# A change to a kernel

A Trainium2 kernel in raw Bass. Each change is traced through the code before it is run; then its result is given, and at the end why.

## The inputs

From the reference program:

~~~python
kernel_name = 'mk_metaformer_d1_conv_nhwc512_r4_fe1062'
_drawn_inputs = setup_inputs
def setup_inputs(seed: int=0):
    np.random.seed(seed)
    _w = jnp.asarray
    def _rec_inputs():
        import jax
        import jax.numpy as jnp
        _gk = jax.random.key(seed)
        x = -0.000125 + 0.9999 * jax.random.normal(jax.random.fold_in(_gk, 1), (16, 16, 16, 128), jnp.float32)
        return x
    x = _rec_inputs()
    def _L0_conv_setup():
        import jax, jax.numpy as jnp
        import numpy as np
        B, H, W, C = (16, 16, 16, 128)
        DIM, VDIM = (64, 64)
        key = jax.random.key(seed)
        ks = jax.random.split(key, 5)
        s = 0.02
        return {'x': jax.random.normal(ks[0], (B, H, W, C), jnp.float32), 'Wq': jax.random.normal(ks[1], (C, DIM), jnp.float32) * s, 'bq': jnp.zeros((DIM,), jnp.float32), 'Wk': jax.random.normal(ks[2], (C, VDIM), jnp.float32) * s, 'bk': jnp.zeros((VDIM,), jnp.float32), 'Wv': jax.random.normal(ks[3], (C, VDIM), jnp.float32) * s, 'bv': jnp.zeros((VDIM,), jnp.float32), 'Wr': jax.random.normal(ks[4], (DIM, C), jnp.float32) * s, 'br': jnp.zeros((C,), jnp.float32)}
    _L0_conv_all = _L0_conv_setup()
    _L0_conv_in = {k: v for k, v in _L0_conv_all.items() if k in ('Wq', 'bq', 'Wk', 'bk', 'Wv', 'bv', 'Wr', 'br')}
    del _L0_conv_all
    def _L0_ffn_setup():
        import jax, jax.numpy as jnp
        import numpy as np
        NUM_EXPERTS = 8
        TOP_K = 2
        key = jax.random.key(seed)
        ks = jax.random.split(key, 6)
        B, S, D, F, E = (2, 512, 128, 384, NUM_EXPERTS)
        scale = 0.02
        return {'x': jax.random.normal(ks[0], (B, S, D), dtype=jnp.float32), 'Wg': jax.random.normal(ks[1], (D, E), dtype=jnp.float32) * scale, 'W1': jax.random.normal(ks[2], (E, D, F), dtype=jnp.float32) * scale, 'W2': jax.random.normal(ks[3], (E, F, D), dtype=jnp.float32) * scale, 'W3': jax.random.normal(ks[4], (E, D, F), dtype=jnp.float32) * scale, 'b3': jax.random.normal(ks[5], (E, F), dtype=jnp.float32) * scale}
    _L0_ffn_all = _L0_ffn_setup()
    _L0_ffn_in = {k: v for k, v in _L0_ffn_all.items() if k in ('Wg', 'W1', 'W2', 'W3', 'b3')}
    del _L0_ffn_all
    return {'x': x, 'L0_conv_Wq': _L0_conv_in['Wq'], 'L0_conv_bq': _L0_conv_in['bq'], 'L0_conv_Wk': _L0_conv_in['Wk'], 'L0_conv_bk': _L0_conv_in['bk'], 'L0_conv_Wv': _L0_conv_in['Wv'], 'L0_conv_bv': _L0_conv_in['bv'], 'L0_conv_Wr': _L0_conv_in['Wr'], 'L0_conv_br': _L0_conv_in['br'], 'L0_ffn_Wg': _L0_ffn_in['Wg'], 'L0_ffn_W1': _L0_ffn_in['W1'], 'L0_ffn_W2': _L0_ffn_in['W2'], 'L0_ffn_W3': _L0_ffn_in['W3'], 'L0_ffn_b3': _L0_ffn_in['b3']}
def setup_inputs(seed=0):
    import zlib
    import numpy as np
    out = dict(_drawn_inputs(seed))
    spreads = {'L0_conv_bq': (0.0, 0.8),
     'L0_conv_bk': (0.0, 0.8),
     'L0_conv_bv': (0.0, 0.8),
     'L0_conv_br': (0.0, 0.1)}
    factors = {'L0_conv_Wq': 8.0,
     'L0_conv_Wk': 8.0,
     'L0_conv_Wv': 8.0,
     'L0_conv_Wr': 8.0,
     'L0_ffn_Wg': 8.0,
     'L0_ffn_W1': 7.884,
     'L0_ffn_W2': 7.832,
     'L0_ffn_W3': 7.863,
     'L0_ffn_b3': 8.0}
    for name, (base, spread) in spreads.items():
        noise = np.random.default_rng([zlib.crc32(name.encode()), seed]).standard_normal(out[name].shape)
        drawn = base * np.exp(spread * noise) if base else spread * noise
        out[name] = jnp.asarray(drawn.astype(out[name].dtype))
    for name, factor in factors.items():
        out[name] = (out[name] * factor).astype(out[name].dtype)
    return out
~~~

## The kernel

This version passes the check below. Parts that the changes do not touch are left out, as marked.

~~~python
from contextlib import ExitStack
import concourse.bass as bass
from concourse import mybir
F32 = mybir.dt.float32
F32R = mybir.dt.float32r
BF16 = mybir.dt.bfloat16
I32 = mybir.dt.int32
U32 = mybir.dt.uint32
ALU = mybir.AluOpType
ACT = mybir.ActivationFunctionType
AX = mybir.AxisListType
P = 128
LN_C_EPS = 1e-6
LN_T_EPS = 1e-5
def ds(start, size):
    return slice(start, start + size) if isinstance(start, int) else bass.ds(start, size)
class Step:
    def __init__(self, pair, offset):
        self.pair, self.offset = pair, offset
        self.par = offset % 2
        self.half = pair + offset // 2
        self.n = pair * 2 + offset
    def shift(self, k):
        return Step(self.pair, self.offset + k)
class Slot:
    def __init__(self, n, ring, tiles):
        self.n, self.size, self.tiles = n, ring, tiles
        self.par = n % 2
        self.ring = n % ring
        self.round = n // ring
    def shift(self, k):
        return Slot(self.n + k, self.size, self.tiles)
    def has(self, k):
        return 0 <= self.n + k < self.tiles
def build(nc, x, Wq, bq, Wk, bk, Wv, bv, Wr, br, Wg, W1, W2, W3, b3, out):
    B, H, W, C = x.shape
# ... lines 37 to 40 left out
    E, _, F = W1.shape
    TPU = 4
    NU = NT // TPU
    IMG = H * W
    K = 2
    KF = F // P
    CE = C + E
    REGION = TOK + P
    NS = (K * TOK + E * (P - 1)) // P
    SPARE = NS - K * TOK // P
    LOADED_FIRST = 3
# ... lines 52 to 56 left out
    FIRST_STEP = 4
    FINAL = 38
    PHASES = ((2, 0, 16), (4, 16, 32), (6, 32, 48), (7, 48, NS))
    PADS_BEHIND = 47
    MOST = max(end - first for _, first, end in PHASES)
    ROW = P + 2
# ... lines 63 to 67 left out
    for unit, _, end in PHASES[:-1]:
# ... lines 69 to 73 left out
    with ExitStack() as ctx:
        def sb(name, shape, dt=F32):
            return ctx.enter_context(nc.sbuf_tensor(name, shape, dt))
        def sem(name):
            return ctx.enter_context(nc.semaphore(name))
        bank = [ctx.enter_context(nc.psum_tensor(f"bank{i}", [P, 512], F32)) for i in range(8)]
        ident = sb("ident", [P, P])
# ... lines 81 to 83 left out
        iota_ei = sb("iota_ei", [P, E], I32)
        region_i = sb("region_i", [P, E], I32)
        region = sb("region", [P, E])
        dest_ids = sb("dest_ids", [P, NT, K], I32)
# ... lines 88 to 96 stand in the diff
        bkv = sb("bkv", [P, 1])
        wq = sb("wq", [P, DIM])
        bq_col = sb("bq_col", [DIM, 1])
        wr = sb("wr", [DIM, CE])
# ... lines 101 to 114 left out
        w_up = sb("w_up", [P, E, 2, 2, F], F32R)
        x_all = sb("x_all", [P, NT, C])
        x1_all = x_all
# ... lines 118 to 124 left out
        shift = sb("shift", [P, 2, TPU])
# ... lines 126 to 136 left out
        row_buf = [sb(f"row_buf{i}", [P, TPU, K, ROW]) for i in range(2)]
# ... lines 138 to 143 left out
        chosen = sb("chosen", [P, K, TPU, E])
        member = sb("member", [P, TPU, E], BF16)
        member_sum = sb("member_sum", [P, E], BF16)
# ... lines 147 to 152 left out
        place = sb("place", [P, TPU, E])
        place_of = sb("place_of", [P, K * TPU, E])
        position = [sb(f"position{i}", [P, K * TPU], I32) for i in range(2)]
# ... lines 156 to 170 left out
        slot_expert = sb("slot_expert", [1, NS], I32)
# ... lines 172 to 180 left out
        act_rows = [sb(f"act_rows{i}", [P, F]) for i in range(2)]
# ... lines 182 to 184 left out
        w_raw = both[:, 0:E * 2 * F].rearrange("p (e j f) -> p e j f", e=E, j=2)
        ys = [sb(f"ys{i}", [P, P]) for i in range(RESULTS)]
        assert E * 2 * F <= NU * K * UC
        second = [both[:, (u * K + 1) * UC:(u * K + 1) * UC + F] for u in range(4)]
        silu_h = second[0:2]
        pool_consts = sem("pool_consts")
        dve_consts = sem("dve_consts")
        kv_in = sem("kv_in")
        small_in = sem("small_in")
# ... lines 194 to 201 stand in the diff
        wq_t_ps = sem("wq_t_ps")
        wq_t_sb = sem("wq_t_sb")
        wqr_ps = sem("wqr_ps")
# ... lines 205 to 209 left out
        proj_in = sem("proj_in")
# ... lines 211 to 243 left out
        rank_ps = sem("rank_ps")
# ... lines 245 to 254 left out
        place_steps = sem("place_steps")
# ... lines 256 to 263 left out
        table_ready = sem("table_ready")
# ... lines 265 to 272 left out
        g_ps = sem("g_ps")
# ... lines 274 to 280 left out
        y_in = [[sem(f"y_in{i}_{k}") for k in range(K)] for i in range(LAST_RING)]
# ... lines 282 to 284 left out
        POOL_CONSTS = 8
        RANK = 2 * CE
        COUNTS = 2 * CE
        EXPERT_LOADS = 16 * 2
        SCATTERS = K * TPU
        block = ctx.enter_context(nc.Block())
        def at_least(eng, semaphore, value):
            if not (isinstance(value, int) and value <= 0):
                eng.wait_ge(semaphore, value)
        def wait_in_front(eng, own, *waits):
            for semaphore, value in waits:
                eng.wait_ge(semaphore, value)
            eng.sem_inc(own, 1)
        def exists(u):
            return 0 <= u.n < NU
# ... lines 300 to 311 left out
        def slot_of_turn(i, k):
            n = TURNS.get(i.n, {}).get(k)
            return None if n is None else Slot(n, RING, NS)
# ... lines 315 to 318 left out
        def h_of(s):
            return bank[0 if spare(s) else 5][:, 0:F]
        def g_of(s):
            return bank[1 if spare(s) else 6][:, 0:F]
        def act_t_of(s):
            return bank[2 if spare(s) else 7][:, 0:F]
# ... lines 325 to 333 stand in the diff
        def pad_region(eng, e):
            n_rows = eng.value_load(count_i[0:1, e:e + 1], min_val=0, max_val=TOK)
            eng.dma_start(sorted_rows[ds(n_rows + e * REGION, P), :], pad_rows[:, e, :]).then_inc(pads_in, 16)
        @block.sync
        def _(sp):
            def load_x(u):
                at_least(sp, x_in[u.par], u.half * 16)
                sp.dma_start(x_all[:, ds(u.n * TPU, TPU), :].rearrange("p (b s) c -> p b (s c)", s=2),
                             x_tok[:, ds(u.n * 2, 2), :]).then_inc(x_in[u.par], 16)
            load_x(Step(0, 0))
            for dst, src in ((wkv[:, 0:VDIM], Wk), (wkv[:, VDIM:P], Wv),
                             (bkv[0:VDIM, :], bk.unsqueeze(1)), (bkv[VDIM:P, :], bv.unsqueeze(1))):
                sp.dma_start(dst, src).then_inc(kv_in, 16)
            for u in range(1, 4):
                load_x(Step(0, u))
# ... lines 349 to 355 stand in the diff
            load_experts_of(LOADED_FIRST, E, late_in)
# ... lines 357 to 362 stand in the diff
                sp.dma_start(sorted_rows[first:first + P, :], pad_rows[:, E + i, :]).then_inc(pads_in, 16)
            def load_rows(s):
                for p, (unit, first, _) in enumerate(PHASES):
                    if s.n == first:
                        if p == len(PHASES) - 1:
                            sp.wait_ge(pads_in, 16 * (E + SPARE))
                        sp.wait_ge(table_ready, p + 1)
                        wait_scattered(sp, Step(0, unit - 1))
                        wait_scattered(sp, Step(0, unit))
                at_least(sp, y_out[s.ring], s.round * 16)
                row = sp.value_load(slot_row[0:1, s.n:s.n + 1], min_val=0, max_val=E * REGION + (SPARE - 1) * P)
                sp.dma_start(xs[s.ring][:], sorted_rows[ds(row, P), :]).then_inc(xs_in[s.ring], 16)
            for n in range(NS):
                load_rows(Slot(n, RING, NS))
                if n == PADS_BEHIND:
                    sp.wait_ge(count_ready, 1)
# ... lines 379 to 388 left out
            sp.wait_ge(half_table, 1)
            for b in range(RING):
                count = sp.value_load(first_half[0:1, b:b + 1], min_val=16, max_val=16 * ((NS + RING - 1) // RING))
                wait_in_front(sp, waited_sp, (y_out[b], count))
            load_half(0)
            for b in range(RING):
                sp.wait_ge(y_out[b], 16 * ((NS - b + RING - 1) // RING))
            load_half(1)
        @block.tensor
        def _(pe):
            def transpose_wq():
                pe.wait_ge(proj_in, 16 * 3)
                nc.tensor.transpose(bank[7][0:DIM, 0:P], wq[:], ident[:]).then_inc(wq_t_ps, 1)
            def weights_product():
                pe.wait_ge(wq_t_sb, 1)
                pe.wait_ge(wr_logits_sb, 2)
                nc.tensor.matmul(bank[3][:, 0:CE], wq_t[:], wr[:], start=True, stop=True).then_inc(wqr_ps, 1)
                pe.wait_ge(bq_wide_ready, 1)
                nc.tensor.matmul(bank[3][:, CE:2 * CE], bq_wide[:], wr[:], start=True, stop=True).then_inc(wqr_ps, 1)
            def transpose_wr():
                nc.tensor.transpose(bank[3][0:C, 0:DIM], wr[:, 0:C], ident[0:DIM, 0:DIM]).then_inc(wr_t_ps, 1)
            def mean_of_wg():
                pe.wait_ge(small_in, 16 * 3)
                pe.wait_ge(dve_consts, 2)
# ... lines 413 to 421 left out
            def transpose_xn(u):
                pe.wait_ge(xn_ready, u.n + 1)
                at_least(pe, exp_done, u.n)
                for t in range(TPU):
                    last = nc.tensor.transpose(bank[0][:, t * P:(t + 1) * P], xn[u.par][:, t, :], ident[:])
                last.then_inc(xnt_ps, 1)
# ... lines 428 to 430 left out
            def transpose_probs(u):
                pe.wait_ge(probs_ready, u.n + 1)
                at_least(pe, mix_sb, u.n)
                at_least(pe, count_read, sum(unit + 1 < u.n for unit, _, _ in PHASES))
                for t in range(TPU):
                    last = nc.tensor.transpose(bank[1][:, t * VDIM:(t + 1) * VDIM],
                                               probs[u.par][0:VDIM, t // 2, (t % 2) * P:(t % 2 + 1) * P],
                                               ident[0:VDIM, 0:VDIM])
                last.then_inc(pk_ps, 1)
# ... lines 440 to 470 left out
            def logits_of_x(u):
                at_least(pe, x1_ready, u.n - 1)
                at_least(pe, x_logits_sb, u.n)
                for t in range(TPU):
                    last = nc.tensor.matmul(bank[2][:, RANK + t * E:RANK + (t + 1) * E],
                                            xn_t[:, t * P:(t + 1) * P], wg_mid[:], start=True, stop=True)
                last.then_inc(x_logits_ps, 1)
            def count_rows(p):
                pe.wait_ge(rows_ready, PHASES[p][0] + 1)
                pe.wait_ge(mix_sb, min(PHASES[p][0] + 2, NU))
                nc.tensor.matmul(bank[1][:, COUNTS:COUNTS + E], all_ones[:], seen[:],
                                 start=True, stop=True).then_inc(counts_ps, 1)
            def rank(u):
                pe.wait_ge(member_ready, u.n + 1)
                pe.wait_ge(x1_ready, u.n + 1)
                o = bank[3][:, RANK:RANK + TPU * E]
                nc.tensor.matmul(o, earlier[:], member[:].rearrange("p t e -> p (t e)"),
                                 start=True, stop=False)
                nc.tensor.matmul(o.rearrange("p (t e) -> p t e", e=E), all_ones[:],
                                 seen[:].unsqueeze(1).broadcast_to([P, TPU, E]), start=False, stop=False)
                for t in range(TPU - 1):
                    rest = TPU - 1 - t
                    last = nc.tensor.matmul(o[:, (t + 1) * E:TPU * E].rearrange("p (t e) -> p t e", e=E), all_ones[:],
# ... lines 494 to 508 stand in the diff
                                     all_ones[:].unsqueeze(1).broadcast_to([P, 4, P]), start=True, stop=True)
            def transpose_rows(s):
                if s.n == FINAL + 1:
                    pe.wait_ge(place_steps, 3 * NU)
                pe.wait_ge(xs_in[s.ring], 16 * s.round + 16)
                nc.tensor.transpose(rows_t_of(s), xs[s.ring][:, 0:P], ident[:]).then_inc(xst_ps, 1)
            def up(s, j, e):
# ... lines 516 to 519 left out
                nc.tensor.matmul(o, xs_hi[s.par][:], w[1], start=False, stop=True).then_inc((h_ps, g_ps)[j], 1)
# ... lines 521 to 543 left out
            experts = {}
            def load_experts(p):
                _, first, end = PHASES[p]
                pe.wait_ge(table_ready, p + 1)
                _, values = nc.values_load_multi_w_load_instructions(
                    slot_expert[0:1, first:end], engines=(mybir.EngineType.PE,), min_val=0, max_val=E - 1,
                    skip_runtime_bounds_check_because="VectorE clamps slot_expert to 0 .. E-1 when it writes it")
                for i in list(experts):
                    if i < first - 6:
                        del experts[i]
                for i, value in enumerate(values):
                    experts[first + i] = value
            def turn(s):
                if s is None:
                    return
                if s.n == -1:
                    pe.wait_ge(up_lo_ready, E)
                    pe.wait_ge(down_in, 16 * KF)
                if s.has(-2):
                    transpose_act(s.shift(-2))
                if s.has(-3):
                    down(s.shift(-3), experts[s.n - 3])
                if s.has(0):
                    pe.wait_ge(xs_lo_ready, s.n + 1)
                if s.has(1):
                    transpose_rows(s.shift(1))
                if s.has(0):
                    if s.n == FINAL + 1:
                        pe.wait_ge(exp_done, NU)
                        pe.wait_ge(count_read, len(PHASES))
                    up(s, 0, experts[s.n])
                    if 0 < s.n <= FINAL:
                        pe.wait_ge(act_ready, s.n)
# ... lines 577 to 636 stand in the diff
                    load_experts(len(PHASES) - 1)
                turn(Slot(n, RING, NS))
        @block.scalar
        def _(act):
            for dst, src in ((wq[:], Wq), (wr[:, 0:C], Wr), (bq_col[:], bq.unsqueeze(1))):
# ... lines 642 to 645 left out
            def copy_wq():
                act.wait_ge(wq_t_ps, 1)
                nc.scalar.activation(wq_t[:], bank[7][0:DIM, 0:P], ACT.Copy).then_inc(wq_t_sb, 1)
            def copy_products():
                act.wait_ge(wqr_ps, 2)
                nc.scalar.activation(wqr[:], bank[3][:, 0:CE], ACT.Copy).then_inc(wqr_sb, 1)
                nc.scalar.activation(bqr[:], bank[3][:, CE:2 * CE], ACT.Copy).then_inc(wqr_sb, 1)
            def copy_wr_t():
                act.wait_ge(wr_t_ps, 1)
                nc.scalar.activation(wr_t, bank[3][0:C, 0:DIM], ACT.Copy).then_inc(wr_t_sb, 1)
            def copy_logits_of_weights():
                act.wait_ge(wr_logits_ps, 2)
                nc.scalar.activation(wr[:, C:CE], bank[3][0:DIM, 2 * CE:2 * CE + E], ACT.Copy).then_inc(wr_logits_sb, 1)
                nc.scalar.activation(br_row[:, C:CE], bank[3][0:2, 2 * CE + E:2 * CE + 2 * E],
                                     ACT.Copy).then_inc(wr_logits_sb, 1)
            def round_br():
                act.wait_ge(small_in, 16 * 3)
                act.wait_ge(wr_logits_sb, 2)
                act.wait_ge(dve_consts, 3)
                nc.scalar.activation(ones_row[:], two_ones[:], ACT.Copy)
                nc.scalar.activation(br_hi[:], br_row[:], ACT.Copy).then_inc(br_hi_ready, 1)
# ... lines 667 to 674 left out
            def copy_xnt(u):
                act.wait_ge(xnt_ps, u.n + 1)
                at_least(act, x_logits_ps, u.n)
                nc.scalar.activation(xn_t[:], bank[0][:], ACT.Copy).then_inc(xnt_sb, 1)
# ... lines 679 to 685 left out
            def normalise_probs(u):
                act.wait_ge(inv_ready, u.n + 1)
                at_least(act, attn_ps, u.n - 1)
                for m in range(2):
                    last = nc.scalar.activation(probs[u.par][:, m, :], exps[:, m, :], ACT.Copy,
                                                scale=inv_sum[:, m:m + 1])
                last.then_inc(probs_ready, 1)
            def copy_pk(u):
                act.wait_ge(pk_ps, u.n + 1)
                at_least(act, xk_ps, u.n)
                nc.scalar.activation(pk[:], bank[1][:, 0:TPU * VDIM].rearrange("p (t v) -> p t v", t=TPU),
                                     ACT.Copy).then_inc(pk_sb, 1)
            def copy_xk(u):
                act.wait_ge(xk_ps, u.n + 1)
                at_least(act, mix_ps, u.n)
                nc.scalar.activation(xk[:], bank[1][:, 3 * P:4 * P], ACT.Copy).then_inc(xk_sb, 1)
            def normalise_t(u):
                act.wait_ge(shift_ready, u.n + 4)
# ... lines 704 to 718 stand in the diff
                nc.scalar.activation(log_var[:], var_eps[:], ACT.Ln).then_inc(log_steps, 1)
                act.wait_ge(log_steps, m.n + 1)
                nc.scalar.activation(rough[:], log_var[:], ACT.Exp, scale=-0.5).then_inc(rough_ready, 1)
# ... lines 722 to 724 left out
            def copy_rows_t(s):
                act.wait_ge(xst_ps, s.n + 1)
                at_least(act, g_ps, s.n - 1)
                nc.scalar.activation(xs_hi[s.par][:], rows_t_of(s), ACT.Copy).then_inc(xs_hi_ready, 1)
            def silu(s):
                act.wait_ge(h_ps, s.n + 1)
                at_least(act, act_ready, s.n - 1)
                nc.scalar.activation(silu_h[s.par][:], h_of(s), ACT.Silu).then_inc(silu_ready, 1)
            def copy_act_t(s):
                act.wait_ge(actt_ps, s.n + 1)
                at_least(act, y_ps, s.n - 1)
                nc.scalar.activation(act_t[s.par][:], act_t_of(s), ACT.Copy).then_inc(act_t_ready, 1)
# ... lines 737 to 743 left out
            def turn(s):
                if s is None:
                    return
                if s.has(-3):
                    scale_result(s.shift(-3))
                if s.has(-2):
                    copy_act_t(s.shift(-2))
                if s.has(1) and s.n >= FINAL:
                    copy_rows_t(s.shift(1))
                if s.has(0):
                    silu(s)
                if s.has(1) and s.n < FINAL:
# ... lines 756 to 763 stand in the diff
                if i.n > FIRST_STEP:
                    nc.scalar.preload_act_table_set("natural_log_exp_and_others")
                if has_norms(later):
                    rough_rstd(later)
                if i.n < 0 and exists(later):
                    normalise_x(later)
                if i.n == -2:
                    copy_wq()
                    copy_wr_t()
# ... lines 773 to 780 stand in the diff
                if exists(old):
                    exp_gap(old)
                if i.n >= FIRST_STEP:
                    nc.scalar.preload_act_table_set("silu_and_others")
                turn(slot_of_turn(i, 1))
                if exists(i):
                    copy_xk(i)
# ... lines 788 to 795 stand in the diff
                turn(slot_of_turn(i, 4))
                if i.n >= 0 and exists(new):
                    normalise_probs(new)
                turn(slot_of_turn(i, 5))
                turn(slot_of_turn(i, 6))
# ... lines 801 to 808 stand in the diff
            def store(u):
                act.wait_ge(res_ready, u.n + 1)
                act.dma_start(out_tok[:, ds(u.n * 2, 2), :],
                              both[:, ds((u.n * K + 1) * UC, UC)].rearrange("p (b m) -> p b m", b=2)
# ... lines 813 to 818 left out
        def _(dve):
            nc.vector.memset(all_ones[:], 1.0).then_inc(dve_consts, 1)
# ... lines 821 to 827 left out
            nc.vector.memset(mean_of, 1.0 / C).then_inc(dve_consts, 1)
            dve.wait_ge(dve_consts, 2)
            nc.vector.memset(two_ones[0:2, :], 1.0).then_inc(dve_consts, 1)
            def convert_consts():
                dve.wait_ge(pool_consts, POOL_CONSTS)
# ... lines 833 to 845 stand in the diff
                ins.then_inc(semaphore, 1)
                dve.wait_ge(semaphore, value)
            def stats_of_x(u):
                wait_in_front(dve, waited_dve, (x_in[u.par], u.half * 16 + 16))
                for t in range(TPU):
                    last = nc.vector.bn_stats(stats[:, 0, t, :],
                                              x_all[:, ds(u.n * TPU + t, 1), :].rearrange("p a c -> p (a c)"))
                last.then_inc(bn_c_steps, 1)
                wait_in_front(dve, waited_dve, (bn_c_steps, u.n * 2 + 1), *mean_var_read(u.n))
                for t in range(TPU):
                    last = nc.vector.bn_aggr(mean_var[:, 0, t, :], stats[:, 0, t, :])
                last.then_inc(bn_c_steps, 1)
# ... lines 858 to 867 left out
            def add_eps(m):
# ... lines 869 to 872 left out
                nc.vector.tensor_tensor(var_eps[:], mean_var[:, :, :, 1], eps[:], ALU.add).then_inc(var_ready, 1)
            def find_shift(m):
# ... lines 875 to 883 left out
                nc.vector.scalar_tensor_tensor(out=shift[:], in0=mean_var[:, :, :, 0], scalar=-1.0, in1=rstd[:],
                                               op0=ALU.mult, op1=ALU.mult).then_inc(shift_ready, 1)
            def split_br():
# ... lines 887 to 890 left out
                nc.vector.scalar_tensor_tensor(out=br_parts[0:2, :], in0=br_lo[:].bitcast(F32), scalar=ident[0:2, 1:2],
                                               in1=br_first[:], op0=ALU.mult, op1=ALU.add).then_inc(br_ready, 1)
# ... lines 893 to 899 left out
            def max_kv(u):
# ... lines 901 to 903 left out
                nc.vector.tensor_scalar(exp_bias[:], neg_max[:], bkv[:, 0:1], bkv[:, 0:1],
                                        ALU.subtract, ALU.add).then_inc(kv_bias, 1)
            def invert_sums(u):
                dve.wait_ge(exp_done, u.n + 1)
                at_least(dve, probs_ready, u.n)
                nc.vector.reciprocal(inv_sum[:], exp_sum[:]).then_inc(inv_ready, 1)
# ... lines 910 to 916 left out
            def scale_x_logits(u):
                dve.wait_ge(x_logits_ps, u.n + 1)
                nc.vector.tensor_tensor(x_logits[u.par][:],
                                        bank[2][:, RANK:RANK + TPU * E].rearrange("p (t e) -> p t e", e=E),
                                        std_x[u.par][:].unsqueeze(2).broadcast_to([P, TPU, E]),
                                        ALU.mult).then_inc(x_logits_sb, 1)
# ... lines 923 to 936 left out
            def scale_gap(u):
                dve.wait_ge(shift_ready, u.n + 4)
                nc.vector.tensor_tensor(gap_scaled[:], gap[:], rstd[:, 1], ALU.mult).then_inc(gap_ready, 1)
            def centre_wg():
                dve.wait_ge(small_in, 16 * 3)
                nc.vector.tensor_copy(br_wide, br_col.broadcast_to([C, P])).then_inc(br_wide_ready, 1)
                dve.wait_ge(wg_mean_ps, 1)
                nc.vector.tensor_tensor(wg_mid[:], wg[:], bank[6][:, 0:E], ALU.subtract).then_inc(wg_mid_ready, 1)
            def choose_experts(u):
                for t in range(TPU):
                    last = nc.vector.max_index(top_idx[:, t, :], top[:, t, :], logits[:, t, :])
                after(last, pick_steps, u.n * 3 + 2)
                nc.vector.tensor_tensor(swapped[:], top_idx[:, :, 0], top_idx[:, :, 1], ALU.is_gt)
                after(nc.vector.tensor_tensor(
                    chosen[:], iota_e[:].unsqueeze(1).unsqueeze(1).broadcast_to([P, K, TPU, E]),
                    top_idx[:, :, 0:K].rearrange("p t k -> p k t").unsqueeze(3).broadcast_to([P, K, TPU, E]),
                    ALU.is_equal), pick_steps, u.n * 3 + 3)
# ... lines 954 to 967 stand in the diff
                                        ALU.mult)
                for k, way in ((0, TOK), (1, -TOK)):
# ... lines 970 to 986 stand in the diff
                links[0] += 1
                ins.then_inc(table_steps, 1)
            def linked():
                dve.wait_ge(table_steps, links[0])
            def share_rows(p):
                last = p == len(PHASES) - 1
# ... lines 993 to 1011 left out
            def fill_slots(p):
                last = p == len(PHASES) - 1
                _, first, end = PHASES[p]
# ... lines 1015 to 1033 left out
                dve.sem_inc(table_ready, 1)
                if not last:
                    nc.vector.tensor_tensor(done_rows[:, 0:E], done_rows[:, 0:E], taken[2][:], ALU.add)
            def count_first_half():
# ... lines 1038 to 1042 left out
                linked()
                nc.vector.tensor_scalar(first_half[:], ring_tiles[:], 1.0, 16.0, ALU.max,
                                        ALU.mult).then_inc(half_table, 1)
            def split_rows(s):
# ... lines 1047 to 1071 stand in the diff
                    max_kv(new)
                if i.n >= 0 and has_norms(later):
                    find_shift(later)
# ... lines 1075 to 1098 stand in the diff
                    add_logits(i)
                    choose_pair(i)
                    add_x(i)
                for p in phase:
                    share_rows(p)
                turn(slot_of_turn(i, 6))
# ... lines 1105 to 1108 left out
                if i.n == -2:
                    dve.wait_ge(proj_in, 16 * 3)
                    nc.vector.tensor_copy(bq_wide[:], bq_col[:].broadcast_to([DIM, P])).then_inc(bq_wide_ready, 1)
                    dve.wait_ge(kv_in, 16 * 4)
                    centre_wg()
                for p in phase:
                    fill_slots(p)
# ... lines 1116 to 1126 stand in the diff
            def add_half(u, k, done):
                x1 = x1_all[:, ds(u.n * TPU, TPU), :].rearrange("p t c -> p (t c)")
                y = both[:, ds((u.n * K + k) * UC, UC)]
                dve.wait_ge(y_in[u.ring][k], u.round * 16 + 16)
                if k == 1:
                    dve.wait_ge(half_ready, NU)
                nc.vector.tensor_tensor(y if k == 1 else x1, x1, y, ALU.add).then_inc(done, 1)
# ... lines 1134 to 1137 left out
        def _(pool):
# ... lines 1139 to 1142 left out
            nc.gpsimd.affine_select(out=ident[:], in_=ident[:], compare_op=ALU.not_equal, fill=1.0, base=0,
                                    pattern=[[-1, P]], channel_multiplier=1).then_inc(pool_consts, 1)
            nc.gpsimd.affine_select(out=earlier[:], in_=earlier[:], compare_op=ALU.is_gt, fill=0.0, base=0,
                                    pattern=[[1, P]], channel_multiplier=-1).then_inc(pool_consts, 1)
            nc.gpsimd.iota(iota_ei[:], [[1, E]], base=0, channel_multiplier=0).then_inc(pool_consts, 1)
            nc.gpsimd.iota(region_i[:], [[REGION, E]], base=0, channel_multiplier=0).then_inc(pool_consts, 1)
            nc.gpsimd.iota(dest_ids[:].rearrange("p (b s) k -> p b s k", s=2), [[2 * P, NT // 2], [1, 2], [TOK, K]],
                           base=0, channel_multiplier=2).then_inc(pool_consts, 1)
            nc.gpsimd.iota(slot_ids_i[:], [[P, NS]], base=0, channel_multiplier=0).then_inc(pool_consts, 1)
            nc.gpsimd.iota(ring_upi[:], [[-P, RING]], base=(PHASES[-1][1] + RING - 1) * P,
                           channel_multiplier=0).then_inc(pool_consts, 1)
            nc.gpsimd.iota(pad_rows[:].bitcast(I32)[:, :, DEST], [[P, E + SPARE]], base=K * TOK,
                           channel_multiplier=1).then_inc(pool_consts, 1)
            def scatter_rows(u, first, end):
                if first == 0:
                    wait_in_front(pool, waited_pool, (tn_ready, u.n + 1), (rows_ready, u.n + 1))
                for c in range(first, end):
                    k, t = c // TPU, c % TPU
                    nc.gpsimd.indirect_dma_start(
                        out=sorted_rows.ap(),
                        out_offset=bass.IndirectOffsetOnAxis(ap=position[u.par][:, c:c + 1], axis=0),
                        in_=row_buf[u.par][:, t, k, :], in_offset=None).then_inc(scattered[u.par], 16)
# ... lines 1165 to 1170 left out
            def turn(s):
                if s is None:
                    return
                if s.has(-4):
                    scatter_result(s.shift(-4))
            def iteration(i):
# ... lines 1177 to 1184 stand in the diff
INPUTS = ("x", "L0_conv_Wq", "L0_conv_bq", "L0_conv_Wk", "L0_conv_bk", "L0_conv_Wv", "L0_conv_bv", "L0_conv_Wr",
          "L0_conv_br", "L0_ffn_Wg", "L0_ffn_W1", "L0_ffn_W2", "L0_ffn_W3", "L0_ffn_b3")
def kernel(**inputs):
# ... lines 1188 to 1200 left out
~~~

## The check

Each version is built for the chip and then run in the instruction-level simulator with its race detector on. The run must end, and the outputs must be finite and agree with the reference within bounds. A version can fail by a data race, a semaphore race, a deadlock, NaN or inf, wrong values, a read of memory that it has not written, or a refusal by the build. The simulator fills memory that was never written with NaN and refuses most reads of bytes that still belong to an earlier tile.

## Change 1, to the kernel above

~~~diff
--- before.py
+++ after.py
@@ -88,9 +88,8 @@
         slot_ids = sb("slot_ids", [1, NS])
         slot_ids_i = sb("slot_ids_i", [1, NS], I32)
         up_to = sb("up_to", [1, E, E])
-        b3_in8 = sb("b3_in8", [E, F])
-        elim = sb("elim", [P, P])
-        b3_row = sb("b3_row", [E, E, P])
+        b3_all = sb("b3_all", [P, E, F])
+        g_b3 = sb("g_b3", [P, F])
         eps = sb("eps", [P, 2, TPU])
         pad_rows = sb("pad_rows", [P, E + SPARE, ROW])
         wkv = sb("wkv", [P, P])
@@ -194,8 +193,7 @@
         b3_in = sem("b3_in")
         early_in = sem("early_in")
         late_in = sem("late_in")
-        elim_ready = sem("elim_ready")
-        up_ps = sem("up_ps")
+        gate_steps = sem("gate_steps")
         up_hi_ready = sem("up_hi_ready")
         up_lo_ready = sem("up_lo_ready")
         down_in = sem("down_in")
@@ -325,9 +323,7 @@
         def rows_t_of(s):
             return bank[3][:, 0:P] if s.n > FINAL else bank[5][:, F:F + P]
         def experts_of_step(i):
-            return {-1: (None, 0), 0: (1, 2), 1: (3, 4), 2: (5, 6), 3: (7, None)}.get(i.n, (None, None))
-        def up_banks(e):
-            return (bank[4], bank[5]) if e % 2 == 0 else (bank[6], bank[7])
+            return {-1: (0,), 0: (1, 2), 1: (3, 4), 2: (5, 6), 3: (7,)}.get(i.n, ())
         def wait_scattered(eng, u):
             if u.n >= 0:
                 eng.wait_ge(scattered[u.par], 16 * SCATTERS * (u.half + 1))
@@ -349,7 +345,6 @@
             def load_experts_of(first, last, done):
                 sp.dma_start(w_raw[:, first:last, 0, :], W1[first:last].rearrange("e c f -> c e f")).then_inc(done, 16)
                 sp.dma_start(w_raw[:, first:last, 1, :], W3[first:last].rearrange("e c f -> c e f")).then_inc(done, 16)
-            sp.dma_start(b3_in8[:], b3).then_inc(b3_in, 16)
             load_experts_of(0, LOADED_FIRST, early_in)
             for u in range(4, NU):
                 load_x(Step(0, u))
@@ -357,6 +352,7 @@
             for k in range(KF):
                 sp.dma_start(w_down[:, :, k * C:(k + 1) * C],
                              W2[:, k * P:(k + 1) * P, :].rearrange("e p d -> p e d")).then_inc(down_in, 16)
+            sp.dma_start(b3_all[:], b3.partition_broadcast(P)).then_inc(b3_in, 16)
             sp.wait_ge(pool_consts, POOL_CONSTS)
             for i in range(SPARE):
                 first = E * REGION + i * P
@@ -494,15 +490,6 @@
                                             member[:, t:t + 1, :].broadcast_to([P, rest, E]),
                                             start=False, stop=(rest == 1))
                 last.then_inc(rank_ps, 1)
-            def remake_up(e):
-                pe.wait_ge(early_in if e < LOADED_FIRST else late_in, EXPERT_LOADS)
-                pe.wait_ge(elim_ready, 1)
-                pe.wait_ge(b3_in, 16)
-                at_least(pe, up_lo_ready, e - 1)
-                h, g = up_banks(e)
-                nc.tensor.matmul(h[:, 0:F], elim[:], w_raw[:, e, 0, :], start=True, stop=True)
-                nc.tensor.matmul(g[:, 0:F], elim[:], w_raw[:, e, 1, :], start=True, stop=False)
-                nc.tensor.matmul(g[:, 0:F], b3_row[:, e, :], b3_in8[:], start=False, stop=True).then_inc(up_ps, 1)
             def keep_busy(n, o=bank[7]):
                 for _ in range(n):
                     nc.tensor.matmul(o[:].rearrange("p (a b) -> p a b", a=4), all_ones[:],
@@ -577,60 +564,50 @@
                     up(s, 1, experts[s.n])
             def iteration(i):
                 later, new, old = i.shift(2), i.shift(1), i.shift(-1)
-                warm_up = 0 <= i.n < FIRST_STEP
-                middle, end = experts_of_step(i)
                 turn(slot_of_turn(i, 0))
-                if exists(i):
+                if exists(i) and i.n > 0:
                     transpose_probs(i)
-                if exists(old):
-                    rank(old)
-                if exists(new):
-                    logits_of_x(new)
                 for p, (unit, _, _) in enumerate(PHASES[:-1]):
                     if i.n - 2 == unit:
                         load_experts(p)
                 turn(slot_of_turn(i, 1))
                 if exists(i):
                     weigh_tokens(i)
+                if exists(new):
+                    logits_of_x(new)
                 if i.n == -2:
                     transpose_wq()
                     transpose_wr()
                     mean_of_wg()
-                if warm_up:
-                    at_least(pe, up_lo_ready, 2 * i.n)
-                    keep_busy(4)
+                    keep_busy(5)
                 turn(slot_of_turn(i, 2))
                 if exists(i):
                     mix_channels(i)
-                if warm_up:
-                    keep_busy(3)
+                if exists(old):
+                    rank(old)
                 turn(slot_of_turn(i, 3))
                 turn(slot_of_turn(i, 4))
                 if exists(i):
                     spread_br(i)
                     attend(i)
+                turn(slot_of_turn(i, 5))
+                if exists(later):
+                    transpose_xn(later)
                 for p, (unit, _, _) in enumerate(PHASES):
                     if old.n == unit:
                         count_rows(p)
-                if middle is not None:
-                    remake_up(middle)
-                turn(slot_of_turn(i, 5))
-                if exists(later):
-                    transpose_xn(later)
                 if i.n == -1:
-                    weights_product()
+                    transpose_probs(new)
                 turn(slot_of_turn(i, 6))
                 turn(slot_of_turn(i, 7))
                 if exists(later):
                     project_kv(later)
                 if i.n == -2:
                     logits_of_weights()
-                if end is not None:
-                    remake_up(end)
-            pe.wait_ge(dve_consts, 1)
-            keep_busy(14)
-            pe.wait_ge(pool_consts, POOL_CONSTS)
-            pe.wait_ge(kv_in, 16 * 4)
+                if i.n == -1:
+                    weights_product()
+                if 0 <= i.n < FIRST_STEP:
+                    keep_busy(6)
             run_units(iteration)
             for n in range(FINAL, NS + 3):
                 if n == PHASES[-1][1]:
@@ -704,15 +681,13 @@
                 wait_scattered(act, u.shift(-2))
                 for t in range(TPU):
                     last = nc.scalar.activation(
-                        row_buf[u.par][:, t, :, 0:C - 1],
-                        x1_all[:, ds(u.n * TPU + t, 1), 0:C - 1].broadcast_to([P, K, C - 1]),
+                        row_buf[u.par][:, t, :, 0:C],
+                        x1_all[:, ds(u.n * TPU + t, 1), :].broadcast_to([P, K, C]),
                         ACT.Identity, bias=shift[:, 1, t:t + 1], scale=rstd[:, 1, t:t + 1])
                 last.then_inc(tn_ready, 1)
             def round_weights(e):
-                act.wait_ge(up_ps, e + 1)
-                for j in range(2):
-                    last = nc.scalar.activation(w_up[:, e, j, 0, :], up_banks(e)[j][:, 0:F], ACT.Copy)
-                last.then_inc(up_hi_ready, 1)
+                act.wait_ge(early_in if e < LOADED_FIRST else late_in, EXPERT_LOADS)
+                nc.scalar.activation(w_up[:, e, :, 0, :], w_raw[:, e], ACT.Copy).then_inc(up_hi_ready, 1)
             def rough_rstd(m):
                 act.wait_ge(var_ready, m.n + 1)
                 at_least(act, shift_ready, m.n)
@@ -756,8 +731,7 @@
                     copy_rows_t(s.shift(1))
             def iteration(i):
                 later, new, old = i.shift(2), i.shift(1), i.shift(-1)
-                middle, _ = experts_of_step(i)
-                _, before = experts_of_step(old)
+                weights = experts_of_step(i)
                 turn(slot_of_turn(i, 0))
                 if exists(i):
                     copy_pk(i)
@@ -773,8 +747,8 @@
                 if exists(new):
                     exp_kv(new)
                 if i.n == -1:
+                    normalise_probs(new)
                     copy_xnt(later)
-                    normalise_probs(new)
                     copy_logits_of_weights()
                     copy_products()
                     round_br()
@@ -788,8 +762,8 @@
                 turn(slot_of_turn(i, 2))
                 if exists(old):
                     normalise_t(old)
-                if before is not None:
-                    round_weights(before)
+                for e in weights[1:]:
+                    round_weights(e)
                 turn(slot_of_turn(i, 3))
                 if i.n >= 0 and exists(later):
                     normalise_x(later)
@@ -801,8 +775,8 @@
                 if i.n != -1 and exists(later):
                     copy_xnt(later)
                 turn(slot_of_turn(i, 7))
-                if middle is not None:
-                    round_weights(middle)
+                for e in weights[:1]:
+                    round_weights(e)
             run_units(iteration)
             for n in range(FINAL, NS + 3):
                 turn(Slot(n, RING, NS))
@@ -833,13 +807,8 @@
                 nc.vector.tensor_copy(iota_e[:], iota_ei[:])
                 nc.vector.tensor_copy(region[:], region_i[:])
                 nc.vector.tensor_copy(ring_up[:], ring_upi[:])
-                nc.vector.tensor_copy(slot_ids[:], slot_ids_i[:])
-                nc.vector.memset(row_buf[0][:, :, :, C - 1], 1.0)
-                nc.vector.memset(row_buf[1][:, :, :, C - 1], 1.0)
-                nc.vector.tensor_scalar(elim[:], ident[:], ident[:, P - 1:P], None, ALU.subtract)
-                nc.vector.memset(b3_row[:], 0.0).then_inc(dve_consts, 1)
+                nc.vector.tensor_copy(slot_ids[:], slot_ids_i[:]).then_inc(dve_consts, 1)
                 dve.wait_ge(dve_consts, 4)
-                nc.vector.tensor_copy(b3_row[:, :, P - 1], ident[0:E, 0:E]).then_inc(elim_ready, 1)
                 nc.vector.tensor_tensor(up_to[:], iota_e[0:1, :].unsqueeze(1).broadcast_to([1, E, E]),
                                         iota_e[0:1, :].unsqueeze(2).broadcast_to([1, E, E]), ALU.is_le)
             def after(ins, semaphore, value):
@@ -954,14 +923,23 @@
                 nc.vector.tensor_tensor(member[:], chosen[:, 0], chosen[:, 1], ALU.add).then_inc(member_ready, 1)
             def split_up(e):
                 dve.wait_ge(up_hi_ready, e + 1)
-                for j in range(2):
-                    last = nc.vector.tensor_tensor(w_up[:, e, j, 1, :], up_banks(e)[j][:, 0:F],
-                                                   w_up[:].bitcast(F32)[:, e, j, 0, :], ALU.subtract)
-                last.then_inc(up_lo_ready, 1)
+                nc.vector.tensor_tensor(w_up[:, e, :, 1, :], w_raw[:, e],
+                                        w_up[:].bitcast(F32)[:, e, :, 0, :], ALU.subtract).then_inc(up_lo_ready, 1)
             def weigh_and_place(u):
                 rows_i = row_buf[u.par][:].bitcast(I32)
+                dve.wait_ge(rank_ps, u.n + 1)
+                after(nc.vector.tensor_tensor(place[:], bank[3][:, RANK:RANK + TPU * E].rearrange("p (t e) -> p t e", e=E),
+                                              region[:].unsqueeze(1).broadcast_to([P, TPU, E]), ALU.add),
+                      place_steps, u.n * 3 + 1)
+                after(nc.vector.tensor_tensor(place_of[:].rearrange("p (k t) e -> p k t e", k=K), chosen[:],
+                                              place[:].unsqueeze(1).broadcast_to([P, K, TPU, E]), ALU.mult),
+                      place_steps, u.n * 3 + 2)
                 wait_scattered(dve, u.shift(-2))
                 dve.wait_ge(gap_exp_ready, u.n + 1)
+                with nc.allow_low_precision("whole numbers below 2^24, and sums of up to four ones"):
+                    nc.vector.tensor_reduce(position[u.par][:], place_of[:], AX.X, ALU.add)
+                    after(nc.vector.tensor_reduce(member_sum[:], member[:].rearrange("p t e -> p e t"), AX.X, ALU.add),
+                          place_steps, u.n * 3 + 3)
                 after(nc.vector.tensor_scalar(gap_den[:], gap_exp[:], 1.0, None, ALU.add), weight_steps, u.n * 2 + 1)
                 after(nc.vector.reciprocal(row_buf[u.par][:, :, 0, WEIGHT], gap_den[:]), weight_steps, u.n * 2 + 2)
                 nc.vector.tensor_tensor(row_buf[u.par][:, :, 1, WEIGHT], gap_exp[:], row_buf[u.par][:, :, 0, WEIGHT],
@@ -970,17 +948,6 @@
                     nc.vector.scalar_tensor_tensor(
                         out=rows_i[:, :, k, DEST], in0=swapped[:], scalar=float(way),
                         in1=dest_ids[:, ds(u.n * TPU, TPU), k], op0=ALU.mult, op1=ALU.add)
-                dve.wait_ge(rank_ps, u.n + 1)
-                after(nc.vector.tensor_tensor(place[:], bank[3][:, RANK:RANK + TPU * E].rearrange("p (t e) -> p t e", e=E),
-                                              region[:].unsqueeze(1).broadcast_to([P, TPU, E]), ALU.add),
-                      place_steps, u.n * 3 + 1)
-                after(nc.vector.tensor_tensor(place_of[:].rearrange("p (k t) e -> p k t e", k=K), chosen[:],
-                                              place[:].unsqueeze(1).broadcast_to([P, K, TPU, E]), ALU.mult),
-                      place_steps, u.n * 3 + 2)
-                with nc.allow_low_precision("whole numbers below 2^24, and sums of up to four ones"):
-                    nc.vector.tensor_reduce(position[u.par][:], place_of[:], AX.X, ALU.add)
-                    after(nc.vector.tensor_reduce(member_sum[:], member[:].rearrange("p t e -> p e t"), AX.X, ALU.add),
-                          place_steps, u.n * 3 + 3)
                 nc.vector.tensor_tensor(seen[:], seen[:], member_sum[:], ALU.add).then_inc(rows_ready, 1)
             links = [0]
             def link(ins):
@@ -1047,25 +1014,43 @@
                 dve.wait_ge(xs_hi_ready, s.n + 1)
                 nc.vector.tensor_tensor(xs_lo[s.par][:], rows_t_of(s), xs_hi[s.par][:].bitcast(F32),
                                         ALU.subtract).then_inc(xs_lo_ready, 1)
+            experts = {}
+            def load_experts(p):
+                _, first, end = PHASES[p]
+                dve.wait_ge(table_ready, p + 1)
+                _, values = nc.values_load_multi_w_load_instructions(
+                    slot_expert[0:1, first:end], engines=(mybir.EngineType.DVE,), min_val=0, max_val=E - 1,
+                    skip_runtime_bounds_check_because="VectorE clamps slot_expert to 0 .. E-1 when it writes it")
+                for i in list(experts):
+                    if i < first - 3:
+                        del experts[i]
+                for i, value in enumerate(values):
+                    experts[first + i] = value
             def gated(s):
+                dve.wait_ge(g_ps, s.n + 1)
+                after(nc.vector.tensor_tensor(g_b3[:], g_of(s),
+                                              b3_all[:, ds(experts[s.n], 1), :].rearrange("p a f -> p (a f)"),
+                                              ALU.add), gate_steps, s.n + 1)
                 dve.wait_ge(silu_ready, s.n + 1)
-                dve.wait_ge(g_ps, s.n + 1)
                 at_least(dve, actt_ps, s.n - 1)
-                nc.vector.tensor_tensor(act_rows[s.par][:], silu_h[s.par][:], g_of(s),
+                nc.vector.tensor_tensor(act_rows[s.par][:], silu_h[s.par][:], g_b3[:],
                                         ALU.mult).then_inc(act_ready, 1)
             def turn(s):
                 if s is None:
                     return
+                if s.n == -1:
+                    dve.wait_ge(b3_in, 16)
                 if s.has(1):
                     split_rows(s.shift(1))
                 if s.has(0):
                     gated(s)
             def iteration(i):
                 later, new, old = i.shift(2), i.shift(1), i.shift(-1)
-                middle, _ = experts_of_step(i)
-                _, before = experts_of_step(old)
                 phase = [p for p, (unit, _, _) in enumerate(PHASES) if old.n == unit]
                 turn(slot_of_turn(i, 0))
+                for p, (unit, _, _) in enumerate(PHASES[:-1]):
+                    if i.n - 2 == unit:
+                        load_experts(p)
                 if i.n < 0 and has_norms(later):
                     find_shift(later)
                 if exists(new):
@@ -1075,24 +1060,25 @@
                 if exists(old):
                     scale_gap(old)
                 turn(slot_of_turn(i, 1))
+                if i.n >= 0 and exists(i.shift(3)):
+                    stats_of_x(i.shift(3))
+                if exists(new):
+                    invert_sums(new)
+                turn(slot_of_turn(i, 2))
                 if exists(new):
                     scale_x_logits(new)
                 if i.n == -1:
                     stats_of_x(i.shift(3))
                     add_eps(i.shift(3))
-                turn(slot_of_turn(i, 2))
-                if exists(new):
-                    invert_sums(new)
-                if i.n == -1:
                     convert_consts()
                     split_br()
-                if exists(old):
-                    weigh_and_place(old)
                 turn(slot_of_turn(i, 3))
                 if exists(i):
                     add_mix_bias(i)
+                if exists(old):
+                    weigh_and_place(old)
                 turn(slot_of_turn(i, 4))
-                if i.n != -1 and exists(i.shift(3)):
+                if i.n < -1 and exists(i.shift(3)):
                     stats_of_x(i.shift(3))
                 turn(slot_of_turn(i, 5))
                 if exists(i):
@@ -1116,11 +1102,12 @@
                 turn(slot_of_turn(i, 7))
                 if exists(i):
                     choose_experts(i)
-                for e in (before, middle):
-                    if e is not None:
-                        split_up(e)
+                for e in experts_of_step(i):
+                    split_up(e)
             run_units(iteration)
             for n in range(FINAL, NS + 3):
+                if n == PHASES[-1][1]:
+                    load_experts(len(PHASES) - 1)
                 turn(Slot(n, RING, NS))
                 if n == FINAL:
                     count_first_half()
@@ -1177,8 +1164,8 @@
                 old = i.shift(-1)
                 for k in range(8):
                     turn(slot_of_turn(i, k))
-                    if exists(old) and 3 <= k < 7:
-                        scatter_rows(old, 2 * (k - 3), 2 * (k - 2))
+                    if exists(old) and k >= 4:
+                        scatter_rows(old, 2 * (k - 4), 2 * (k - 3))
             run_units(iteration)
             for n in range(FINAL, NS + 4):
                 turn(Slot(n, RING, NS))
~~~

### Trace

1. The diff, in order.
- Buffers: `b3_in8`, `elim`, `b3_row` go. `b3_all` [P,E,F] and `g_b3` [P,F] come.
- Semaphores: `elim_ready`, `up_ps` go. `gate_steps` comes.
- `experts_of_step` returns tuples; `up_banks` (banks 4 to 7) goes.
- SP: the `b3` load becomes a broadcast into `b3_all`, after the `down_in` loads.
- PE: `remake_up` goes.
- PE iteration: `rank`, `logits_of_x`, `transpose_probs`, `count_rows`, `weights_product`, `keep_busy` move, and four lines before `run_units` go.
- ACT: rows take 0:C; `round_weights` reads `w_raw`; at step -1 `normalise_probs` precedes `copy_xnt`; weight rounding moves.
- DVE: `convert_consts` shrinks, `split_up` reads `w_raw`, `weigh_and_place` is reordered, register loads of experts are added, `gated` gains an add, and the iteration is reordered.
- Pool: scatters start at turn 4 rather than 3.

2. Space and shapes. `b3_all` costs 8·384·4 = 12288 bytes and `g_b3` 1536. Removed are 1536 + 512 + 4096 = 6144. Growth is 7680 bytes per partition; too many allocations are left out to form a total.

3. The new operands of `gated`. `g_of(s)` is PSUM, `b3_all[:, ds(experts[s.n], 1), :]` is SBUF, [P,384] each, output SBUF fp32. One PSUM tensor input is legal on VectorE. The DVE turn at s.n = -1 waits `b3_in` for 16, before slot 0 reads `b3_all`, and `after(..., gate_steps, s.n + 1)` orders the write of `g_b3` before the multiply. Slot 0 waits for 1, slot 38 for 39; one increment per slot matches.

4. Is `experts[s.n]` loaded on DVE in time? `load_experts(p)` runs after turn 0 at `i.n - 2 == unit`, so steps 4, 6, 8, 9 for slots 0-15, 16-31, 32-47, and 48 onward at n == 48 outside. Wait, the first three phases only (units 2, 4, 6) load inside the iteration, so steps 4, 6, 8; step 9 was wrong. PE loads at the same positions relative to turn 1. `TURNS` is left out, but PE's table serves slot s at the same turn, so the key exists by the time DVE needs it. The deletion bound `first - 3` keeps slots the DVE still uses, since `gated` takes only s.n.

5. Expert weights. Steps -1 to 3 round 0; 1,2; 3,4; 5,6; 7 on ACT. For pairs, `weights[1:]` is rounded at turn 2 and `weights[:1]` at turn 7. So expert 2 is rounded before expert 1 in step 0, while `split_up` runs 1 then 2. Does DVE's count match? `split_up(1)` waits `up_hi_ready` for 2, and the second increment is expert 2's, so on a count alone expert 1 might be read before it is rounded. The branches need checking: at step 0, `for e in weights[1:]` gives (2,), and it runs ahead of `for e in weights[:1]`, (1,). `round_weights(2)` makes the count 2. DVE then passes `up_hi_ready >= 2` in `split_up(1)` and reads `w_up[:, 1, :, 0, :]`, which ACT writes only at turn 7 of step 0. Nothing printed on that wait orders the two. `split_up` sits at DVE's turn 7 after `choose_experts`, and its predecessors depend on ACT work of step 0, yet ACT's expert 1 copy is its last item of the step, so none of those predecessors can wait for it.

6. This makes a read of `w_up` for expert 1, slice 0, concurrent with ACT's write. The same holds for (3,4) and (5,6): `split_up(3)` waits for 4, which expert 4 supplies. `w_up` there may still be unwritten. DVE and ACT are separate queues, so only the semaphore could order them. `split_up(2)` waits for 3, which does cover both, but too late for expert 1.

7. Now the PE waits removed in front of `run_units`: `pe.wait_ge(dve_consts, 1)`, `pe.wait_ge(pool_consts, POOL_CONSTS)`, `pe.wait_ge(kv_in, 16 * 4)`. The first covered `all_ones` for `keep_busy(14)`; `keep_busy(5)` at step -2 follows `mean_of_wg`, which waits `dve_consts` for 2, so that one is covered.

8. Who now orders `ident` before PE? Pool writes it with `affine_select(out=ident[:]...)`, incrementing `pool_consts`. At step -2 the first PE work is `transpose_wq`: `pe.wait_ge(proj_in, 16 * 3)`, then `transpose(bank[7][0:DIM, 0:P], wq[:], ident[:])`. `proj_in` counts three DMAs that ACT issues at its start, none dependent on Pool. Before it at step -2, all `exists` tests on i = -2 and new = -1 are false and no slot turn can exist. So PE's read of `ident` has no edge from Pool's write.

9. Could an earlier DVE or ACT wait supply it? DVE waits `pool_consts` in `convert_consts`, at step -1, later than this transpose. `transpose_wr` adds no wait either. The definition of `run_units` is left out, but it receives only `iteration`, with no engine to wait on. Per the Trainium skill's overview, engines have their own streams and synchronize only through semaphores, so the Pool write and the PE read are unordered. In time the DMA fixed cost of about 2 µs probably lets Pool finish first, so values may look right, but order is missing on every schedule.

10. `wkv` loses the `kv_in` wait too. `project_kv`'s body is left out, so it is not judged.

11. Deadlock at step -1. PE: `logits_of_x(0)`, `transpose_xn(1)`, then `transpose_probs(0)` waiting `probs_ready` 1. ACT gives it after `exp_kv(0)` and `invert_sums(0)`, before `copy_xnt(1)`. DVE's `invert_sums` precedes `scale_x_logits`. `weights_product` follows `project_kv(1)`, and ACT serves `copy_xnt(1)` before `copy_products`. No cycle appears.

12. `rank(old)` follows `mix_channels(i)`, and `weigh_and_place(old)` follows `add_mix_bias(i)` on DVE, the same order. `position` is written after `wait_scattered(dve, u.shift(-2))`, and Pool still waits `rows_ready`. `slot_ids` now carries the fourth `dve_consts` increment, so `dve.wait_ge(dve_consts, 4)` is met. Silu's overwrite of `w_raw` bytes follows PE's wait `up_lo_ready` for E.

13. Weighing. Unordered accesses stand: PE's read of `ident` at step -2, missing on all schedules, and DVE's reads of the rounded weights of experts 1, 3 and 5, from step 0 on. The former comes first. Stale values or NaN would need Pool to be slower than the DMAs. The forecast is a data race on `ident` between Pool and TensorE, reported by the race detector.

Verdict before the run: it fails with a data race (chance of passing: 3 in 100).

### Result

The version failed with a data race.

~~~text
RaceCondition: Single-core race (core 0)
READ(ident) without proper synchronization with prior op WRITE(ident) which is Pool instruction #9, but this READ is only synchronized with Pool instructions through #4.
Prior Instruction I-9750 :  PL TensorScalarAffineSelect out=[dt.float32@ident_set:[[128, 128], [1, 128]]] in=[R[Pool_val_1065353216_9751], dt.float32@ident_set:[[128, 128], [1, 128]]] base=0 pattern=[[-1, 128]] channel_multiplier=1 compare_op=AluOpType.not_equal fill_value=nan  update:S[pool_consts]++1
Current Instruction I-1495 :  PE Matmult wait:S[proj_in]>=48 out=[dt.float32@bank7_set:[[512, 64], [1, 128]]] in=[dt.float32@ident_set:[[128, 128], [1, 128]], dt.float32@wq_set:[[64, 128], [1, 64]]] start_tensor_calc=True stop_tensor_calc=True is_transpose=True tile_size=(128, 64) tile_position=(0, 0)  update:S[wq_t_ps]++1
~~~

## Trying a fix

Step 8 found it: `transpose_wq` waits `proj_in` 48 and reads `ident`, synchronized through Pool #4, not #9. The dropped PE waits return, `kv_in` likely needed for `wkv`. Step 5's swapped rounding is reordered. `keep_busy(5)` overwrites bank 7 before `copy_wq` reads it; bank 0 is free.

~~~diff
--- before.py
+++ after.py
@@ -580,5 +580,5 @@
                     transpose_wr()
                     mean_of_wg()
-                    keep_busy(5)
+                    keep_busy(5, bank[0])
                 turn(slot_of_turn(i, 2))
                 if exists(i):
@@ -609,4 +609,6 @@
                 if 0 <= i.n < FIRST_STEP:
                     keep_busy(6)
+            pe.wait_ge(pool_consts, POOL_CONSTS)
+            pe.wait_ge(kv_in, 16 * 4)
             run_units(iteration)
             for n in range(FINAL, NS + 3):
@@ -763,5 +765,5 @@
                 if exists(old):
                     normalise_t(old)
-                for e in weights[1:]:
+                for e in weights[:1]:
                     round_weights(e)
                 turn(slot_of_turn(i, 3))
@@ -776,5 +778,5 @@
                     copy_xnt(later)
                 turn(slot_of_turn(i, 7))
-                for e in weights[:1]:
+                for e in weights[1:]:
                     round_weights(e)
             run_units(iteration)
~~~

The waits cover all eight Pool constants and the four `kv_in` loads, and neither depends on PE. Rounding now goes 0, 1, 2 up to 7, so `up_hi_ready` at e + 1 covers expert e. `transpose_xn` overwrites bank 0 later in PE order. Expert 0 is rounded earlier, waiting only for loads. The moved PE work and left-out bodies may still hide an unordered PSUM access, which is the main risk. Chance of passing: 72 in 100.

The patched version failed with a data race.

~~~text
RaceCondition: Single-core race (core 0)
WRITE(g_b3) without proper synchronization with prior op READ(g_b3) which is DVE instruction #671, but this WRITE is only synchronized with DVE instructions through #670.
Prior Instruction I-9225 : DVE TensorTensor wait:S[actt_ps]>=38 out=[dt.float32@act_rows1_set:[[384, 128], [1, 384]]] in=[dt.float32@both_set+1536:[[8192, 128], [1, 384]], dt.float32@g_b3_set:[[384, 128], [1, 384]]] op=AluOpType.mult  update:S[act_ready]++1
Current Instruction I-9229 : DVE TensorTensor out=[dt.float32@g_b3_set:[[384, 128], [1, 384]]] in=[dt.float32@bank6_set:[[512, 128], [1, 384]], dt.float32@b3_all_set:R[DVE_tmp_9234][[3072, 128], [1, 384]]] op=AluOpType.add  update:S[gate_steps]++1
~~~

### A second try, on top of the first

The first faults are gone; another that they hid shows, and the patch fell short of it. The prior multiply waits `actt_ps` for 38, which is s.n - 1, so it is slot 39 and its increment makes `act_ready` 40. The current add is slot 40 and overwrites `g_b3`, still counted as being read by DVE instruction #671. Up to `FINAL`, 38, PE waits `act_ready` for s.n between `up(s, 0)` and `up(s, 1)`, so `g_ps` carries the previous multiply's completion to DVE. Past 38 that PE wait is skipped, and `g_ps` then vouches only for older multiplies. The change's single `g_b3` buffer set this off. With the single `g_b3` kept, a repair must order each add after the preceding multiply. A wait in `gated` for `act_ready` s.n says that directly for every slot, without another buffer.

~~~diff
--- before.py
+++ after.py
@@ -1031,4 +1031,5 @@
             def gated(s):
                 dve.wait_ge(g_ps, s.n + 1)
+                at_least(dve, act_ready, s.n)
                 after(nc.vector.tensor_tensor(g_b3[:], g_of(s),
                                               b3_all[:, ds(experts[s.n], 1), :].rearrange("p a f -> p (a f)"),
~~~

Each multiply increments `act_ready` once, so s.n is reached exactly when slot s.n - 1 has read `g_b3`; slot 0 waits for nothing. The multiply stands earlier in DVE's own queue, so no deadlock arises, and no space is added. The run had already reached slot 40, past every step in which weights are prepared. The tail slots, with their alternate banks, and the final additions remain unseen, and the change leaves their waits alone. Chance of passing: 88 in 100.

The patched version passed the check.

The run confirms that the patched version passes the check; it was not run on a chip. The wait cures the `g_b3` race and only gives up starting an add before the previous multiply completes. Three phrases are false: "The dropped PE waits return", since `pe.wait_ge(dve_consts, 1)`, the first wait of step 7, stays out; "the change leaves their waits alone", since it added `gate_steps` and `load_experts` waits there; and "before `copy_wq` reads it", since the printed lines only leave that order open. The bank and rounding hunks were not tested alone, and neither was the `kv_in` wait, whose need rests on the left-out body of `project_kv`.

## Why change 1 failed

Two rules decide the case. The Trainium skill's architecture overview says that engines run their own streams in parallel and synchronize only through semaphores. Before the change, `pe.wait_ge(pool_consts, POOL_CONSTS)` in front of `run_units(iteration)` ordered every Pool constant before TensorE's first transpose. The three `proj_in` loads, issued by ScalarE, do not depend on Pool's write of `ident`.

The second rule is the one the race detector applied to `g_b3`: on VectorE, a write after an earlier compute instruction's read of the same bytes also needs a wait that covers the reader's completion, or an explicit drain. Before the change there was no `g_b3`; `act_rows` and `silu_h` alternate by `s.par`, and `at_least(dve, actt_ps, s.n - 1)` covers the reuse of `act_rows`.

A chip has the same missing edge on `ident`. If the loads complete before Pool finishes, the transpose takes an incomplete identity and `wq_t` is wrong. How often that would happen is not run, and neither is what a chip does with the `g_b3` reuse.

The trace in hindsight. The forecast was right. Steps 8 and 9 decided it: the `proj_in` wait alone stands before the read of `ident`, and DVE's own `pool_consts` wait comes later.

Steps 5 and 6 found a second fault: `up_hi_ready` reaches 2 through expert 2. The patched version lacks it, since `weights[:1]` now comes at turn 2 and `weights[1:]` at turn 7. No run reported that fault.

Step 3 checked that the add to `g_b3` comes before the multiply, but not that the next slot's add comes after it. The first try's run showed that race.

Step 7 checked only `all_ones` for `keep_busy(5)` and missed its default `bank[7]`, which `copy_wq` reads. This is likely a further race that no run reported; the patched version uses `bank[0]`, and `mean_of_wg` is partly left out.

Step 9's timing is a guess. Steps 2, 4 (`TURNS`) and 10 rested on left-out lines, as did `run_units` in step 9.

To carry over. When a change drops start-up waits on one engine, find that engine's first read of each constant those waits covered and look for another semaphore edge from its writer. When it adds filler matmuls, check also which PSUM bank they overwrite and who still reads it. When it adds a single buffer between two instructions of a loop, check the next write against the last read as well, in every range of the loop.
